# A change to a kernel

A Trainium2 kernel in raw Bass. Each change is traced through the code before it is run; then its result is given, and at the end why.

## The inputs

The reference program's inputs, by name, type and shape:

~~~text
x: float32 [8, 256, 128]
ctx_1024: float32 [8, 256, 128]
mask_BxSxS2_bf1: bool [8, 256, 256]
L0_attn_mem: float32 [64, 128]
L0_attn_wq: float32 [128, 128]
L0_attn_wk: float32 [128, 128]
L0_attn_wv: float32 [128, 128]
L0_attn_wo: float32 [128, 128]
L0_attn_w1: float32 [512, 128]
L0_attn_b1: float32 [512]
L0_attn_w2: float32 [128, 512]
L0_attn_b2: float32 [128]
L0_attn_lin1: float32 [128, 128]
L0_attn_lin2: float32 [128, 128]
L0_attn_alpha: float32 []
L0_attn_theta: float32 []
L0_xattn_wq: float32 [128, 128]
L0_xattn_bq: float32 [128]
L0_xattn_wk: float32 [128, 128]
L0_xattn_bk: float32 [128]
L0_xattn_wv: float32 [128, 128]
L0_xattn_bv: float32 [128]
L0_xattn_wo: float32 [128, 128]
L0_xattn_bo: float32 [128]
L0_ffn_router_w: float32 [8, 128]
L0_ffn_w1: float32 [8, 128, 512]
L0_ffn_w2: float32 [8, 512, 128]
L1_attn_W_Q: float32 [128, 128]
L1_attn_W_K: float32 [128, 128]
L1_attn_W_V: float32 [128, 128]
L1_xattn_igate_w: float32 [8, 384]
L1_xattn_igate_b: float32 [8]
L1_xattn_fgate_w: float32 [8, 384]
L1_xattn_fgate_b: float32 [8]
L1_xattn_out_w: float32 [128]
L1_ffn_gate_w: float32 [8, 128]
L1_ffn_gate_b: float32 [8]
L1_ffn_expert_w: float32 [8, 128, 128]
L1_ffn_expert_b: float32 [8, 128]
~~~

## The kernel

This version passes the check below. Parts that the changes do not touch are left out, as marked.

~~~python
from contextlib import ExitStack
import concourse.bass as bass
from concourse import mybir
F32 = mybir.dt.float32
BF16 = mybir.dt.bfloat16
U8 = mybir.dt.uint8
U32 = mybir.dt.uint32
ALU = mybir.AluOpType
ACT = mybir.ActivationFunctionType
AX = mybir.AxisListType
P = 128
B, S, D = 8, 256, 128
NB = 2
STEPS = B // NB
T = NB * S
NC = T // P
QC = S // P
M = 64
KW = M + S
HID = 512
FC = HID // P
H0, DH0 = 4, 32
WIN = 64
KB = P + WIN
H1, DH1 = 16, 8
E = 8
CAP = int(1.25 * B * S * 2 / E) + 1
TILES = 6
ROWS = 108
SLOTS = TILES * ROWS
HALF = SLOTS // 2
assert CAP <= SLOTS
PAIRS = 2 * NC
H2, DH2 = 8, 16
GR = NB * H2
EPS = 1e-5
NEG = -float(2 ** 100)
LOG_EXP = "natural_log_exp_and_others"
TERMS = [(0, 0), (0, 1), (0, 2), (1, 0), (1, 1), (2, 0)]
class Signal:
    def __init__(self, sem, per=1, primed=0, extra=0):
        self.sem, self.per, self.primed, self.extra = sem, per, primed, extra
    def count(self, step):
        return self.per + (self.extra if is_first(step) else 0)
    def at(self, step, n=None):
        n = self.count(step) if n is None else n
        return self.sem, self.before(step)[1] + n
    def before(self, step):
        return self.sem, step * self.per + self.primed + (0 if is_first(step) else self.extra)
    def prime(self, eng):
        eng.sem_inc(self.sem, self.primed)
def is_first(step):
    return isinstance(step, int) and step == 0
def wait_apart(eng, passed, sem, value):
    eng.wait_ge(sem, value)
    eng.sem_inc(passed.sem, 1)
class Chain:
    def __init__(self, eng, links, step):
        self.eng, self.links, self.step, self.n = eng, links, step, 0
    def link(self, ins, apart=None):
        self.n += 1
        ins.then_inc(self.links.sem, 1)
        if apart:
            wait_apart(self.eng, apart, *self.links.at(self.step, self.n))
        else:
            self.eng.wait_ge(*self.links.at(self.step, self.n))
    def mark(self, ins):
        self.n += 1
        ins.then_inc(self.links.sem, 1)
        return self.n
    def wait(self, n):
        self.eng.wait_ge(*self.links.at(self.step, n))
    def close(self):
        assert self.n == self.links.count(self.step), (self.links.sem, self.n)
def decoder_kernel(nc, a, out, parts_dram):
    with ExitStack() as ctx:
        def sb(name, shape, dt=F32, scope=ctx):
            return scope.enter_context(nc.sbuf_tensor(name, shape, dt))
        def signal(name, per=1, primed=0, extra=0):
            return Signal(ctx.enter_context(nc.semaphore(name)), per, primed, extra)
        bank = [ctx.enter_context(nc.psum_tensor(f"bank{i}", [P, 512], F32)) for i in range(8)]
# ... lines 82 to 127 left out
        load_w = signal("load_w")
        passed = signal("passed")
        const_ready = signal("const_ready")
        zeros_made = signal("zeros_made", 6)
        masks_made = signal("masks_made", 11)
        sums_zero = signal("sums_zero")
        dve_pro = signal("dve_pro", 3)
        xin_loaded = signal("xin_loaded", 16)
# ... lines 136 to 145 left out
        NU = NB * QC
        MU_C = NB * H2
        scores_a = signal("scores_a", NU, extra=1)
        max_a = signal("max_a", NU, extra=1)
        exp_a = signal("exp_a", NU, extra=1)
        norm_a = signal("norm_a", NU, extra=1)
        pT_a = signal("pT_a", NU, extra=1)
        pTa_copied = signal("pTa_copied", NU, extra=1)
        pTb_copied = signal("pTb_copied", NU, extra=1)
        pv_a = signal("pv_a", NU, extra=1)
        oT_copied = signal("oT_copied", 1, extra=1)
        swa_ready = signal("swa_ready", 1, extra=1)
        vT_copied = signal("vT_copied", 1, extra=1)
        zT_a = signal("zT_a", FC, extra=1)
        z_copied = signal("z_copied", FC, extra=1)
        hT_a = signal("hT_a", FC, extra=FC)
        pred_a = signal("pred_a", 1)
        e_ready = signal("e_ready", 1)
        eT_tr = signal("eT_tr", 1)
        etok_copied = signal("etok_copied", 1, extra=1)
        zd_ready = signal("zd_ready", NC, extra=1)
        sg_ready = signal("sg_ready", NC, extra=1)
        dz_ready = signal("dz_ready", NC, extra=1)
        grads_ready = signal("grads_ready", NC, extra=1)
        grads_added = signal("grads_added", 1)
        dve_a = signal("dve_a", 2 * NU + 2 * NC, extra=2 + 1 + 2)
        upd_pe = signal("upd_pe")
        upd_dve = signal("upd_dve")
        updated = signal("updated")
        SR = 2 * DH1 * len(TERMS)
        ones16 = sb("ones16", [NB * H2, S])
        neg_pm = sb("neg_pm", [96, 2, S], BF16)
        fb_parts = sb("fb_parts", [96, E * P], BF16)
        stacks = ExitStack()
        q_stack = sb("q_stack", [SR, H1 // 2, T], BF16, scope=stacks)
        k_stack = sb("k_stack", [SR, H1 // 2, 2, T], BF16, scope=stacks)
        v_aug = sb("v_aug", [P, NC, H1, 32], scope=stacks)
        neg_max = sb("neg_max", [96, 2, S], BF16, scope=stacks)
        x_in = sb("x_in", [P, NC, P], scope=stacks)
        xT_in = sb("xT_in", [P, T], scope=stacks)
        ctxT = sb("ctxT", [P, T], scope=stacks)
        def counted_on(old, per):
            return Signal(old.sem, per, primed=old.before(STEPS)[1])
        b_x_loaded = signal("b_x_loaded", 32)
        ctxT_loaded = signal("ctxT_loaded", 16)
        masks_loaded = signal("masks_loaded", 32)
# ... lines 192 to 216 left out
        q_stacked = signal("q_stacked", 16 * len(TERMS))
        k_stacked = signal("k_stacked", 16 * 12)
        v_aug_ready = signal("v_aug_ready")
        XU = NB * H1
        s_ready = signal("s_ready", XU)
        s_read = signal("s_read", XU)
        MG = XU // 8
        AHEAD = 14
        mx_tr = signal("mx_tr", MG)
        neg_max_ready = signal("neg_max_ready", MG)
        sT_ready = signal("sT_ready", XU)
        exp_ready = signal("exp_ready", XU)
        G = 4
        pv_ready = signal("pv_ready", NB * G)
        o_copied = signal("o_copied", NB * 2)
        o_tr = signal("o_tr", NB)
        o_tok_ready = signal("o_tok_ready", NB)
        o_tok_tr = signal("o_tok_tr")
        o_T_ready = signal("o_T_ready")
        wo_ready = signal("wo_ready")
        x_plus = signal("x_plus")
        x_summed = signal("x_summed")
        var_m = signal("var_m", NB)
        rstd_m = signal("rstd_m", 2 * NB)
        x_norm_m = signal("x_norm_m", NC)
        x_tr_m = signal("x_tr_m", NB)
        xt_m = counted_on(scores_a, NB)
        r_scored = signal("r_scored")
        share_diff = signal("share_diff")
        share_exp = signal("share_exp")
        picked = signal("picked")
        ranks = signal("ranks")
        slots_zero = signal("slots_zero", 16 * E)
        slots_ready = counted_on(max_a, 1)
        x_twice = counted_on(exp_a, 1)
        scattered = signal("scattered", 16 * PAIRS)
        rows_loaded = [signal(f"rows_loaded{j}", 16) for j in range(2)]
        rows_tr = counted_on(norm_a, 2)
        rowsT_ready = counted_on(pT_a, 2)
        up_ready = signal("up_ready", 2 * FC)
        he_ready = signal("he_ready", 2 * FC)
        down_ready = signal("down_ready", 2)
        rows_out = counted_on(pTa_copied, 2)
# ... lines 260 to 301 left out
        MU = NB * H2
        DEEP = 3
# ... lines 304 to 318 left out
        FU = len(f_units)
# ... lines 320 to 347 left out
        zs = sb("zs", [P, FC, T + M], scope=scope_a)
        dz_sum = sb("dz_sum", [P, HID], scope=scope_a)
        stage = ExitStack()
        qT = sb("qT", [P, T], scope=stage)
# ... lines 352 to 354 left out
        probsT_b = sb("probsT_b", [WIN, 2, H0 * P], scope=stage)
# ... lines 356 to 359 left out
        sl = sb("sl", [P, 2, HID], scope=stage)
        dz = sb("dz", [P, 2, HID], scope=stage)
        stage.close()
        scope_a.close()
# ... lines 364 to 422 left out
        X = sb("X", [P, 2, NC, P], scope=scope_c)
        XT = sb("XT", [P, 2, T], scope=scope_c)
        Y = sb("Y", [P, NC, P], scope=scope_c)
        R = sb("R", [P, NC, P], scope=scope_c)
# ... lines 427 to 474 left out
        expert_in = nc.dram_tensor("expert_in", (E * SLOTS + PAIRS * P, D), F32, kind="Internal").ap()
        expert_out = nc.dram_tensor("expert_out", (E * SLOTS, D), F32, kind="Internal").ap()
        block = ctx.enter_context(nc.Block())
        units = [(b, c) for b in range(NB) for c in range(QC)] + [(0, None)]
        def chunks(i):
            return NC + (1 if is_first(i) else 0)
        def s_banks(u):
            return (bank[5], bank[6]) if u % 2 == 0 else (bank[0], bank[2])
        v_banks = (bank[4], bank[7])
        def zd_banks(c):
            return (bank[5], bank[4])[c % 2], (bank[6], bank[2], bank[7])[c % 3]
        def q_bank(n):
            return bank[4 + n % 4] if n < 12 else (bank[4], bank[5], bank[2])[n % 3]
        def e_bank(n):
            return bank[4 + n % 2]
        def c_bank(n):
            return bank[6 + n % 2]
# ... lines 492 to 494 left out
        def k_bank(n):
            return bank[6 + n % 2] if n < 20 else bank[4 + n % 4]
# ... lines 497 to 528 left out
        def of_heads(n, part):
            return parts_dram[n, part].rearrange("(p f) t -> f p t", f=2 * DH1)
        @block.sync
        def _(sp):
            for dst, src in first_w:
                sp.dma_start(dst, src).then_inc(first_loaded.sem, 16)
            def load_xin(i):
                sp.dma_start(xin[:, :, M:KW], a["xT"][:, bass.ds(i * T, T)].rearrange("d (b t) -> d b t", b=NB)).then_inc(xin_loaded.sem, 16)
            def load_xtok(i):
                sp.dma_start(xtok[:, 0:NC, :], a["x"].rearrange("b s d -> (b s) d")[bass.ds(i * T, T), :].rearrange("(c p) d -> p c d", p=P)).then_inc(xtok_loaded.sem, 16)
# ... lines 539 to 541 left out
            load_xtok(0)
            sp.wait_ge(*sums_zero.at(0))
            for dst, src in late_w:
                sp.dma_start(dst, src).then_inc(late_loaded.sem, 16)
            sp.wait_ge(*zeros_made.at(0))
            for e in range(E):
                sp.dma_start(expert_in[e * SLOTS:(e + 1) * SLOTS].rearrange("r d -> (r d)").rearrange("(p f) -> p f", p=P), no_rows[:]).then_inc(slots_zero.sem, 16)
            with sp.Fori(0, STEPS - 1) as i:
                sp.wait_ge(*zd_ready.before(i + 1))
                load_xin(i + 1)
                sp.wait_ge(*grads_ready.before(i + 1))
                load_xtok(i + 1)
            def load_x(i):
                rows_of = bass.ds(i * T, T)
                sp.dma_start(xT_in[:], a["xT"][:, rows_of]).then_inc(b_x_loaded.sem, 16)
                sp.dma_start(x_in[:], a["x"].rearrange("b s d -> (b s) d")[rows_of, :].rearrange("(c p) d -> p c d", p=P)).then_inc(b_x_loaded.sem, 16)
            def load_masks(i):
                rows_of = bass.ds(i * T, T)
                sp.dma_start(mask_q[:], a["mask_BxSxS2_bf1"].rearrange("b q k -> (b q) k")[rows_of, :].rearrange("(c p) k -> p c k", p=P)).then_inc(masks_loaded.sem, 16)
                sp.dma_start(mask_k[:], a["maskT"].rearrange("b k q -> (b k) q")[rows_of, :].rearrange("(c p) q -> p c q", p=P)).then_inc(masks_loaded.sem, 16)
            def load_ctxT(i):
                sp.dma_start(ctxT[:], a["ctxT"][:, bass.ds(i * T, T)]).then_inc(ctxT_loaded.sem, 16)
            def save_k(i):
                sp.wait_ge(*k_parts_ready.at(i))
                sp.dma_start(parts_dram[0].rearrange("j d t -> d j t"), k_parts[:]).then_inc(k_saved.sem, 16)
            def save_q(i):
                for j in range(3):
                    sp.wait_ge(*q_parts_ready.at(i, j + 1))
                    sp.dma_start(parts_dram[1, j], q_parts[:, j, :]).then_inc(q_saved[j].sem, 16)
            def stack_k(i):
                sp.wait_ge(*k_saved.at(i))
                for s in range(2):
                    for r, (_, part) in enumerate(TERMS):
                        lo = (2 * r + s) * DH1
                        sp.dma_start(k_stack[lo:lo + DH1, :, s, :], of_heads(0, part)[DH1 * s:DH1 * (s + 1)]).then_inc(k_stacked.sem, 16)
            def stack_q(i):
                for j in range(3):
                    sp.wait_ge(*q_saved[j].at(i))
                    for r in [r for r, term in enumerate(TERMS) if term[0] == j]:
                        sp.dma_start(q_stack[2 * DH1 * r:2 * DH1 * (r + 1)], of_heads(1, j)).then_inc(q_stacked.sem, 16)
# ... lines 582 to 589 left out
            def mix(i, following):
                if following:
# ... lines 592 to 594 left out
                    load_x(i + 1)
                    wait_apart(sp, passed, *masks_ready.at(i))
                    load_masks(i + 1)
                    save_k(i + 1)
# ... lines 599 to 601 left out
                    stack_q(i + 1)
            with sp.Fori(0, STEPS - 1) as i:
                mix(i, True)
            sp.wait_ge(*scattered.at(STEPS - 1))
            sp.wait_ge(*x_twice.at(STEPS - 1))
            def load_rows(e):
                sp.dma_start(rows[0:ROWS, e % 2], expert_in[e * SLOTS:(e + 1) * SLOTS].rearrange("(t p) d -> p t d", p=ROWS)).then_inc(rows_loaded[e % 2].sem, 16)
            for e in range(2):
                load_rows(e)
            def load_ctx(i):
                sp.dma_start(c_ctxT[:], a["ctxT"][:, bass.ds(i * T, T)]).then_inc(c_ctxT_loaded.sem, 16)
            def load_ctx_tok(i):
                sp.dma_start(ctx_tok[:], a["ctx_1024"].rearrange("b s d -> (b s) d")[bass.ds(i * T, T), :].rearrange("(c p) d -> p c d", p=P)).then_inc(ctx_tok_loaded.sem, 16)
            def load_kpad2(i):
                for h in range(H2):
                    r = slice(DH2 * h, DH2 * h + DH2)
                    sp.dma_start(kpad2[r, h, :], a["ctxT"][r, bass.ds(i * T, T)]).then_inc(kpad2_loaded.sem, 16)
# ... lines 619 to 629 left out
            def save(i):
                sp.dma_start(out.rearrange("b s d -> (b s) d")[bass.ds(i * T, T), :].rearrange("(c p) d -> p c d", p=P), Y[:]).then_inc(out_saved.sem, 16)
# ... lines 632 to 644 left out
            save(STEPS - 1)
            sp.wait_ge(*out_saved.before(STEPS))
        @block.gpsimd
        def _(pool):
            def select(made, tile, op, fill, base, pattern, channel):
                made.link(pool.affine_select(out=tile, in_=tile, compare_op=op, fill=fill, base=base,
                                             pattern=pattern, channel_multiplier=channel))
# ... lines 652 to 666 left out
            pool.memset(head_sel[:], 0.0)
            pool.memset(row_sel[:], 0.0)
            pool.memset(eps[:], EPS)
            pool.iota(iota_e[:], pattern=[[1, E]], base=0, channel_multiplier=0, allow_small_or_imprecise_dtypes=True)
            pool.iota(first_slot[:], pattern=[[SLOTS, E]], base=0, channel_multiplier=0, allow_small_or_imprecise_dtypes=True)
            pool.iota(trash[:], pattern=[[P, PAIRS]], base=E * SLOTS, channel_multiplier=1, allow_small_or_imprecise_dtypes=True)
            for t in (q_stack, k_stack, neg_max, neg_pm, v_aug, seen, fb_parts):
                pool.memset(t[:], 0.0)
            pool.memset(ones16[:], 1.0)
            made = Chain(pool, masks_made, 0)
            made.link(pool.memset(ones_b[:], 1.0))
            pool.memset(v_aug[:, :, :, DH1:DH1 + 1], 1.0)
            select(made, future_b[:], ALU.is_ge, NEG, 0, [[-1, P]], 1)
            select(made, past_b[:], ALU.is_ge, NEG, 0, [[1, P]], -1)
            select(made, before_b[:], ALU.is_gt, 0.0, 0, [[1, P]], -1)
            for part in range(3):
                rows = slice(32 * part, 32 * part + H1)
                select(made, head_sel[rows], ALU.not_equal, 1.0, 0, [[-1, H1], [0, P]], 1)
                select(made, row_sel[32 * part:32 * part + 1], ALU.not_equal, 1.0, 0, [[0, P]], 1)
            made.link(pool.tensor_copy(ident_b[:], ident[:]))
            made.close()
            def residual(i):
                pool.wait_ge(*x_norm_h.at(i))
                pool.tensor_tensor(x_res[:], X1, x_bo_rows[:].unsqueeze(1).to_broadcast([P, NC, P]), ALU.add).then_inc(x_plus.sem, 1)
            def split_k(i):
                pool.wait_ge(*kh_ready.at(i))
                pool_chain = Chain(pool, pool_b, i)
                pool_chain.link(pool.tensor_tensor(kr[:], kf[:], k_parts[:, 0, :], ALU.subtract), passed)
                pool_chain.link(pool.tensor_copy(k_parts[:, 1, :], kr[:]))
                pool.tensor_tensor(k_parts[:, 2, :], kr[:], k_parts[:, 1, :], ALU.subtract).then_inc(k_parts_ready.sem, 1)
                pool_chain.close()
            def masks(i):
                wait_apart(pool, passed, *masks_loaded.at(i))
                pool.tensor_scalar(add_q[:], mask_q[:], -1.0, -NEG, ALU.add, ALU.mult)
                pool.tensor_scalar(add_k[:], mask_k[:], -1.0, -NEG, ALU.add, ALU.mult).then_inc(masks_ready.sem, 1)
            def mix(i, following):
                if following:
                    split_k(i + 1)
                    wait_apart(pool, passed, *sT_ready.at(i))
                    masks(i + 1)
                pool.wait_ge(*x_norm_m.at(i))
                pool.tensor_tensor(vT_all[:, bass.ds(i * T, T)], Xm[:].rearrange("p c d -> p (c d)"), Xm[:].rearrange("p c d -> p (c d)"), ALU.add).then_inc(x_twice.sem, 1)
                if following:
                    residual(i + 1)
                wait_apart(pool, passed, *slots_ready.at(i))
                for n in range(PAIRS):
                    pool.indirect_dma_start(expert_in, bass.IndirectOffsetOnAxis(slot_i[:, n:n + 1], 0), Xm[:, n % NC, :], None).then_inc(scattered.sem, 16)
# ... lines 714 to 716 left out
            pool.wait_ge(*slots_zero.at(0))
            with pool.Fori(0, STEPS - 1) as i:
                mix(i, True)
            mix(STEPS - 1, False)
# ... lines 721 to 725 left out
            def gather(i):
                wait_apart(pool, passed, *spots_ready.at(i))
                for b in range(NB):
                    for n in [j * NC + b * QC + c for j in range(2) for c in range(QC)]:
                        pool.indirect_dma_start(pair_rows[:, n, :], None, expert_out, bass.IndirectOffsetOnAxis(spot_i[:, n:n + 1], 0)).then_inc(gathered[b].sem, 16)
            def context_values(i):
                if i > 0:
                    pool.wait_ge(*pv2_ready.at(i - 1))
                wait_apart(pool, passed, *ctx_tok_loaded.at(i))
                pool.tensor_scalar(v2_aug[:, :, :, 0:DH2], ctx_tok[:].rearrange("p c (h d) -> p c h d", h=H2), float(DH2) ** -0.5, None, ALU.mult).then_inc(v2_ready.sem, 1)
            def keep_past(i):
                for n in range(MU):
                    wait_apart(pool, passed, *decay_made.at(i, n + 1))
                    blocks = decay[:, n % DEEP, :].rearrange("p (k q) -> p k q", q=P)[:, 0:3:2, :]
                    pool.affine_select(out=blocks, in_=blocks, compare_op=ALU.is_ge, fill=0.0, base=0,
                                       pattern=[[0, 2], [1, P]], channel_multiplier=-1).then_inc(decay_ready.sem, 1)
# ... lines 742 to 755 left out
        def _(pe):
# ... lines 757 to 762 left out
            def swa_and_gradients(i):
                nu, last_c = chunks(i), chunks(i) - 1
                pe.wait_ge(*xin_loaded.at(i))
                pe.matmul(bank[5][:], w["L0_attn_wqT"][:], xin[:, :, M:KW], start=True, stop=True)
# ... lines 767 to 788 left out
                def transposes(u):
# ... lines 790 to 792 left out
                    else:
                        pe.wait_ge(*pTa_copied.at(i, u))
                        pe.wait_ge(*pTb_copied.at(i, u))
                    wait_apart(pe, passed, *norm_a.at(i, u + 1))
                    s = u % 2
                    for h in range(H0):
# ... lines 799 to 804 left out
                def outputs(u):
                    b, c = units[u]
                    s = u % 2
                    pe.wait_ge(*pTb_copied.at(i, u + 1))
                    wait_apart(pe, passed, *pTa_copied.at(i, u + 1))
                    if c is None:
                        pe.wait_ge(*z_copied.at(i, FC))
# ... lines 812 to 822 left out
                scores(0)
                if not is_first(i):
                    pe.wait_ge(*grads_added.before(i))
                scores(1)
                for u in range(nu):
# ... lines 828 to 831 left out
                    if u == 0:
                        pe.wait_ge(load_w.sem, 16 * len(loads_w))
                    elif u < FC:
                        pe.wait_ge(*z_copied.at(i, u))
                    if u < FC:
# ... lines 837 to 839 left out
                pe.matmul(bank[0][:], w["L0_attn_woT"][:], oT[:, 0:T], start=True, stop=True).then_inc(swa_ready.sem, 1)
                if is_first(i):
                    pe.matmul(bank[2][:, 0:M], w["L0_attn_woT"][:], oT[:, T:T + M], start=True, stop=True).then_inc(swa_ready.sem, 1)
                    for k in range(FC):
# ... lines 844 to 846 left out
                for k in range(FC):
                    last = pe.matmul(bank[3][:], w2T[:, k, :], hT[:, k, 0:T], start=(k == 0), stop=(k == FC - 1))
                if is_first(i):
                    for k in range(FC):
                        last = pe.matmul(bank[4][:, 0:M], w2T[:, k, :], hT[:, k, T:T + M], start=(k == 0), stop=(k == FC - 1))
                last.then_inc(pred_a.sem, 1)
                pe.wait_ge(*e_ready.at(i))
                for c in range(NC):
                    last = pe.transpose(bank[7][:, c * P:(c + 1) * P], eT[:, c * P:(c + 1) * P], ident[:])
                if is_first(i):
                    last = pe.transpose(bank[1][0:M, 0:P], eT[:, T:T + M], ident[:])
                last.then_inc(eT_tr.sem, 1)
                pe.wait_ge(*vT_copied.at(i))
                pe.wait_ge(*etok_copied.at(i))
                def z_and_dh(c):
                    n = P if c < NC else M
                    zb, db = zd_banks(c)
                    if c >= 3:
                        pe.wait_ge(*dz_ready.at(i, c - 2))
                    if c >= 2:
                        pe.wait_ge(*sg_ready.at(i, c - 1))
                    cols = slice(c * P, c * P + n)
                    for k in range(FC):
                        pe.transpose(zb[0:n, k * P:(k + 1) * P], zs[:, k, cols], ident[:])
                    pe.matmul(db[0:n], eT[:, c * P:c * P + n], w2[:], start=True, stop=True).then_inc(zd_ready.sem, 1)
                if is_first(i):
                    pe.wait_ge(*z_copied.at(i))
                for c in range(3):
                    z_and_dh(c)
                pe.wait_ge(*xtok_loaded.at(i))
                for c in range(last_c + 1):
                    n, s = (P if c < NC else M), c % 2
                    pe.wait_ge(*dz_ready.at(i, c + 1))
                    pe.matmul(bank[0][:], xtok[0:n, c, :], dz[0:n, s], start=(c == 0), stop=(c == last_c))
                    pe.matmul(bank[1][:, 0:1], etok[0:n, c, :], ones[0:n, 0:1], start=(c == 0), stop=(c == last_c), skip_group_check=True)
                    pe.matmul(bank[3][:], etok[0:n, c, :], ht[0:n, s], start=(c == 0), stop=(c == last_c)).then_inc(grads_ready.sem, 1)
                    if c + 3 <= last_c:
                        z_and_dh(c + 3)
            swa_and_gradients(0)
            with pe.Fori(0, STEPS - 1) as i:
                swa_and_gradients(i + 1)
            pe.wait_ge(*grads_added.before(STEPS))
            for k in range(FC):
                pe.matmul(bank[5][:, k:k + 1], dz_sum[:, k * P:(k + 1) * P], ones[:, 0:1], start=True, stop=True)
            for k in range(FC):
                last = pe.transpose(bank[4][:, k * P:(k + 1) * P], grad2[:, k * P:(k + 1) * P], ident[:])
            last.then_inc(upd_pe.sem, 1)
            def head(i, n):
                if n < FC:
                    if n == 0:
                        pe.wait_ge(*b_x_loaded.at(i))
                        pe.wait_ge(*kf_ready.at(i))
                    else:
                        pe.wait_ge(*hT_b.at(i, n))
                    pe.matmul(bank[1][:], w1T_new[:, n * P:(n + 1) * P], xT_in[:], start=True, stop=True).then_inc(zT_b.sem, 1)
                if n == 4:
                    pe.wait_ge(*hT_b.at(i))
                    pe.matmul(bank[1][:], w["L0_attn_lin1T"][:], vT_all[:, bass.ds(i * T, T)], start=True, stop=True).then_inc(lin1.sem, 1)
                if n == 5:
                    pe.wait_ge(*g_ready.at(i, 1))
                    for k in range(FC):
                        last = pe.matmul(bank[1][:], w2T_new[:, k, :], hT[:, k, 0:T], start=(k == 0), stop=(k == FC - 1))
                    last.then_inc(out_mem.sem, 1)
                if n == 6:
# ... lines 911 to 925 left out
            def keys(i):
                pe.wait_ge(*ctxT_loaded.at(i))
                pe.matmul(bank[1][:], w["L0_xattn_wkT"][:], ctxT[:], start=True, stop=True).then_inc(k_b.sem, 1)
            def values_of(i):
                for c in range(NC):
                    last = pe.matmul(bank[5][:, c * P:(c + 1) * P], ctxT[:, c * P:(c + 1) * P], w["L0_xattn_wvT"][:], start=True, stop=True)
                last.then_inc(v_b.sem, 1)
            early = {0: "keys", 2: 0, 4: 1, 6: 2, 8: 3, 10: 4, 12: 5}
            later = {4: 6, 9: 7, 17: 8, 20: 9}
            def mix(i, following):
# ... lines 936 to 939 left out
                def scores_q(n):
                    b, h = n // H1, n % H1
                    if n >= 4 and n != 14:
                        pe.wait_ge(*s_read.at(i, n - 3 if n < 14 else n - 2))
                    for c in range(QC):
                        last = pe.matmul(q_bank(n)[:, c * S:(c + 1) * S],
                                         q_stack[:, h // 2, b * S + c * P:b * S + (c + 1) * P],
                                         k_stack[:, h // 2, h % 2, b * S:(b + 1) * S], start=True, stop=True)
                    last.then_inc(s_ready.sem, 1)
                def maxima_T(m):
                    pe.wait_ge(*s_read.at(i, 8 * (m + 1)))
                    if m > 0:
                        pe.wait_ge(*neg_max_ready.at(i, m))
                    for c in range(QC):
                        last = pe.transpose(bank[3][0:8, c * P:(c + 1) * P], mx[:, c, 8 * (m % 2):8 * (m % 2) + 8], ident[:])
                    last.then_inc(mx_tr.sem, 1)
                def scores_k(n):
# ... lines 957 to 959 left out
                    if n < 2:
                        pe.wait_ge(*s_read.at(i, n + 11))
                    elif n < 20:
                        pe.wait_ge(*exp_ready.at(i, n - 1))
                    else:
# ... lines 965 to 974 left out
                def values(b, g):
                    pe.wait_ge(*exp_ready.at(i, b * H1 + 4 * g + 4))
                    if g % 2 == 0 and (b > 0 or g > 0):
                        pe.wait_ge(*o_copied.at(i, 2 * b + g // 2))
                    for c in range(QC):
                        for j in range(4):
                            last = pe.matmul(bank[0][32 * j:32 * j + 32, (g % 2) * S:(g % 2 + 1) * S],
                                             v_aug[:, b * QC + c, 4 * g + j, :], pT[:, g % 2, j, c, :],
                                             start=(c == 0), stop=(c == QC - 1))
                    last.then_inc(pv_ready.sem, 1)
                def outputs_T(b):
                    pe.wait_ge(*o_copied.at(i, 2 * b + 2))
                    if b > 0:
                        pe.wait_ge(*o_tok_ready.at(i, b))
                    for g in range(G):
                        for c in range(QC):
                            last = pe.transpose(bank[2 + c][:, g * P:(g + 1) * P], o_heads[:, g, c * P:(c + 1) * P], ident[:])
                    last.then_inc(o_tr.sem, 1)
                for n in range(AHEAD):
# ... lines 994 to 996 left out
                    if following and n in early:
                        if n == 0:
                            keys(i + 1)
                        else:
                            head(i + 1, early[n])
                pe.wait_ge(*slots_ready.before(i))
                for g in range(NB * G + 1):
                    for n in range(4 * g, min(4 * g + 4, XU)):
# ... lines 1005 to 1048 left out
            def experts():
                def to_columns(e):
                    pe.wait_ge(*rows_loaded[e % 2].at(e // 2))
                    for half in range(2):
                        if e > 0:
                            pe.wait_ge(*rowsT_ready.at(e - 1, half + 1))
                        for t in range(TILES // 2):
                            last = pe.transpose(bank[half][:, t * ROWS:(t + 1) * ROWS], rows[0:ROWS, e % 2, half * (TILES // 2) + t, :], ident[0:ROWS, 0:ROWS])
                        last.then_inc(rows_tr.sem, 1)
                def up(e):
                    for k in range(FC):
                        for half in range(2):
                            n = 2 * k + half
                            if k == 0:
                                pe.wait_ge(*rowsT_ready.at(e, half + 1))
                            if n >= 4:
                                pe.wait_ge(*he_ready.at(e, n - 3))
                            elif e > 0:
                                pe.wait_ge(*he_ready.at(e - 1, n + 5))
                            pe.matmul(bank[4 + n % 4][:, 0:HALF], moe_w1[:, e, k * P:(k + 1) * P], rowsT[:, e % 2, half * HALF:(half + 1) * HALF],
                                      start=True, stop=True).then_inc(up_ready.sem, 1)
                def down(e):
                    pe.wait_ge(*he_ready.at(e))
                    for part in range(2):
                        if e > 0:
                            pe.wait_ge(*rows_out.at(e - 1, part + 1))
                        for t in range(TILES // 2):
                            col = (part * (TILES // 2) + t) * ROWS
                            for k in range(FC):
                                last = pe.matmul(bank[2 + part][0:ROWS, t * P:(t + 1) * P], he[:, e % 2, k, col:col + ROWS], moe_w2[:, e, k, :],
                                                 start=(k == 0), stop=(k == FC - 1))
                        last.then_inc(down_ready.sem, 1)
# ... lines 1081 to 1088 left out
            def first(i, n):
# ... lines 1090 to 1145 left out
                if n == 8:
                    wait_apart(pe, passed, *pm_ready.at(i))
                    for c in range(QC):
                        pe.transpose(bank[0][:, c * GR:(c + 1) * GR], ga[:, c * P:(c + 1) * P], ident[0:GR, 0:GR])
# ... lines 1150 to 1152 left out
            def gate_products(i, j):
                for b in range(NB):
                    src = XT[:, i % 2, b * S:(b + 1) * S] if j == 0 else c_ctxT[:, b * S:(b + 1) * S]
                    last = pe.matmul(bank[1][0:32 + NB * H2, 0:S], gates_w[:, b, j, :], src,
                                     start=(j == 1 and b == 0), stop=(j == 0 and b == NB - 1))
                return last
            def second(i, following):
                par = i % 2
                def decays(n):
                    if n >= 2:
                        pe.wait_ge(*decay_made.at(i, n - 1))
                    pe.matmul(e_bank(n)[:, 0:S], head_sel[:, n, :], neg_pm[:, par, :], start=True, stop=True).then_inc(eu_ready.sem, 1)
                def context_scores(n):
                    b, h = n // H2, n % H2
                    if n >= 2:
                        pe.wait_ge(*c_ready.at(i, n - 1))
                    for lo, q0, width, c in ((0, b * S, S, 0), (S, b * S + P, P, 1)):
                        last = pe.matmul(c_bank(n)[:, lo:lo + width], kpad2[:, h, b * S + c * P:b * S + (c + 1) * P],
                                         XT[:, par, q0:q0 + width], start=True, stop=True)
                    last.then_inc(cs_ready.sem, 1)
                def mixed(n):
                    b, g = n // 2, n % 2
                    pe.wait_ge(*c_ready.at(i, 4 * n + 4))
                    for c, lo, q0, width in ((0, 0, 0, S), (1, S, P, P)):
                        for j in range(4):
                            last = pe.matmul(bank[2 + b][32 * j:32 * j + 32, g * S + q0:g * S + q0 + width],
                                             v2_aug[:, b * QC + c, 4 * g + j, :], cT[:, g, j, lo:lo + width],
                                             start=(c == 0), stop=(c == 1))
                    last.then_inc(pv2_ready.sem, 1)
                def back_to_tokens(b):
                    pe.wait_ge(*o5_copied.at(i, b + 1))
                    for c in range(QC):
                        for g in range(2):
                            last = pe.transpose(bank[2 + b][:, (c * 2 + g) * P:(c * 2 + g + 1) * P], o5[:, b, g, c * P:(c + 1) * P], ident[:])
                    last.then_inc(o5_tr.sem, 1)
# ... lines 1188 to 1247 left out
        def _(act):
            act.wait_ge(*mem_qk.at(0))
            act.copy(qT_mem[:], bank[1][:, 0:M]).then_inc(mem_q_done.sem, 1)
            def swa_and_gradients(i):
# ... lines 1252 to 1261 left out
                def exponentials(u):
                    n, keys, s = (M, M, u % 2) if units[u][1] is None else (P, KB, u % 2)
                    act.wait_ge(*max_a.at(i, u + 1))
                    for h in range(H0):
                        last = act.activation(probs[0:n, s, h, 0:keys], probs[0:n, s, h, 0:keys], ACT.Exp,
                                              bias=stats[0:n, s, 4 + h:5 + h], scale=float(DH0) ** -0.5,
                                              accum_out=stats[0:n, s, 8 + h:9 + h])
                    last.then_inc(exp_a.sem, 1)
# ... lines 1270 to 1291 left out
                if is_first(i):
# ... lines 1293 to 1297 left out
                    for k in range(FC):
                        act.activation(hT[:, k, T:T + M], zs[:, k, T:T + M], ACT.Silu).then_inc(hT_a.sem, 1)
                if is_first(i):
                    act.wait_ge(*swa_ready.at(i))
                    act.copy(vT_mem[:], bank[2][:, 0:M]).then_inc(vT_copied.sem, 1)
                act.wait_ge(*eT_tr.at(i))
                act.copy(etok[:, 0:NC, :], bank[7][:].rearrange("p (c d) -> p c d", c=NC)).then_inc(etok_copied.sem, 1)
                if is_first(i):
                    act.copy(etok[0:M, NC, :], bank[1][0:M, 0:P]).then_inc(etok_copied.sem, 1)
                for c in range(chunks(i)):
                    n, s = (P if c < NC else M), c % 2
                    act.wait_ge(*zd_ready.at(i, c + 1))
                    if c >= 2:
                        act.wait_ge(*dz_ready.at(i, c - 1))
                        act.wait_ge(*grads_ready.at(i, c - 1))
                    act.activation(th[0:n, s], zd_banks(c)[0][0:n], ACT.Tanh, scale=0.5)
                    act.activation(ht[0:n, s], zd_banks(c)[0][0:n], ACT.Silu).then_inc(sg_ready.sem, 1)
            swa_and_gradients(0)
            with act.Fori(0, STEPS - 1) as i:
                swa_and_gradients(i + 1)
            def head(i, n):
# ... lines 1319 to 1337 left out
            def keys(i):
                act.wait_ge(*k_b.at(i))
                act.activation(kf[:], bank[1][:], ACT.Identity, bias=x_bk[:, 0:1]).then_inc(kf_ready.sem, 1)
                act.wait_ge(*kf_ready.at(i))
                act.copy(k_parts[:, 0, :], kf[:]).then_inc(kh_ready.sem, 1)
            def roots(mean_var, log, root, var, done, at):
                for b in range(NB):
                    cc = slice(b * QC, (b + 1) * QC)
                    act.wait_ge(*at(var, b + 1))
                    act.activation(log[:, cc], mean_var[:, cc, 1], ACT.Ln, bias=eps[:, 0:1]).then_inc(done.sem, 1)
                    act.wait_ge(*at(done, 2 * b + 1))
                    act.activation(root[:, cc], log[:, cc], ACT.Exp, scale=-0.5).then_inc(done.sem, 1)
            later = {5: 6, 13: 7, 18: 8}
            def mix(i, following):
                def copy_outputs(b, half):
                    act.wait_ge(*pv_ready.at(i, b * G + 2 * half + 2))
                    if b > 0 and half == 0:
                        act.wait_ge(*o_tr.at(i, b))
                    act.copy(o_heads[:, 2 * half:2 * half + 2, :], bank[0][:].rearrange("p (g q) -> p g q", g=2)).then_inc(o_copied.sem, 1)
# ... lines 1357 to 1370 left out
                copy_outputs(1, 1)
                if not following:
                    act.preload_act_table_set(LOG_EXP)
                act.wait_ge(*o_tok_tr.at(i))
# ... lines 1375 to 1381 left out
            def experts():
                for e in range(E):
                    for n in range(2 * FC):
                        k, half = n // 2, n % 2
                        act.wait_ge(*up_ready.at(e, n + 1))
                        if n == 0 and e >= 2:
                            act.wait_ge(*down_ready.at(e - 2))
                        act.activation(he[:, e % 2, k, half * HALF:(half + 1) * HALF], bank[4 + n % 4][:, 0:HALF], ACT.Silu).then_inc(he_ready.sem, 1)
            def root(mean_var, log, out, var, done, i, half=0):
                act.wait_ge(*var.at(i, var.per * (half + 1) // (done.per // 2)))
                act.activation(log[:], mean_var[:, :, 1], ACT.Ln, bias=eps[:, 0:1]).then_inc(done.sem, 1)
                act.wait_ge(*done.at(i, 2 * half + 1))
                act.activation(out[:], log[:], ACT.Exp, scale=-0.5).then_inc(done.sem, 1)
# ... lines 1395 to 1436 left out
                def copy_mixed(b):
                    act.wait_ge(*pv2_ready.at(i, 2 * b + 2))
                    act.copy(o5[:, b], bank[2 + b][:].rearrange("p (g q) -> p g q", g=2)).then_inc(o5_copied.sem, 1)
# ... lines 1440 to 1482 left out
            for n in range(9):
                head(0, n)
            with act.Fori(0, STEPS - 1) as i:
                mix(i, True)
            mix(STEPS - 1, False)
# ... lines 1488 to 1497 left out
        def _(dve):
            for t in (gates_w, grad_b, grad1, grad2, dz_sum):
                last = dve.memset(t[:], 0.0)
            last.then_inc(sums_zero.sem, 1)
            dve.wait_ge(*zeros_made.at(0, 1))
            dve.wait_ge(*mem_q_done.at(0))
# ... lines 1504 to 1509 left out
            def swa_and_gradients(i):
                nu = chunks(i)
                chain = Chain(dve, dve_a, i)
                dve.wait_ge(*qk_ready.at(i))
# ... lines 1514 to 1516 left out
                def maxima(u):
                    b, c = units[u]
                    n, keys, s = (M, M, u % 2) if c is None else (P, KB, u % 2)
                    if u >= 2:
                        dve.wait_ge(*pT_a.at(i, u - 1))
                    wait_apart(dve, passed, *scores_a.at(i, u + 1))
                    mask = mem_mask if c is None else window
                    for h in range(H0):
# ... lines 1525 to 1529 left out
                def normalise(u):
                    n, keys, s = (M, M, u % 2) if units[u][1] is None else (P, KB, u % 2)
                    dve.wait_ge(*exp_a.at(i, u + 1))
                    chain.link(dve.reciprocal(stats[0:n, s, 12:16], stats[0:n, s, 8:12]))
                    dve.tensor_tensor(probs[0:n, s, :, 0:keys], probs[0:n, s, :, 0:keys],
                                      stats[0:n, s, 12:16].unsqueeze(2).to_broadcast([n, H0, keys]), ALU.mult).then_inc(norm_a.sem, 1)
# ... lines 1536 to 1542 left out
                        dve.memset(probsT_b[:, s, 0:1], 0.0).then_inc(pTb_copied.sem, 1)
                    else:
                        dve.tensor_copy(probsT_b[:, s], bank[4][0:WIN]).then_inc(pTb_copied.sem, 1)
                    if u + 2 < nu:
                        maxima(u + 2)
                    if u + 1 < nu:
                        normalise(u + 1)
                dve.wait_ge(*swa_ready.at(i, 1))
                dve.tensor_copy(vT_all[:, bass.ds(i * T, T)], bank[0][:]).then_inc(vT_copied.sem, 1)
                dve.wait_ge(*vT_copied.at(i))
                dve.wait_ge(*pred_a.at(i))
                last = dve.scalar_tensor_tensor(eT[:, 0:T], bank[3][:], b2[:, 0:1], vT_all[:, bass.ds(i * T, T)], ALU.add, ALU.subtract)
                if is_first(i):
                    chain.link(dve.scalar_tensor_tensor(eT[:, T:T + M], bank[4][:, 0:M], b2[:, 0:1], vT_mem[:], ALU.add, ALU.subtract))
                    last = dve.tensor_scalar(eT[:, T:T + M], eT[:, T:T + M], float(B), None, ALU.mult)
                last.then_inc(e_ready.sem, 1)
                for c in range(chunks(i)):
                    n, s = (P if c < NC else M), c % 2
                    dve.wait_ge(*sg_ready.at(i, c + 1))
                    if c >= 2:
                        dve.wait_ge(*grads_ready.at(i, c - 1))
                    chain.link(dve.scalar_tensor_tensor(sl[0:n, s], ht[0:n, s], -1.0, th[0:n, s], ALU.add, ALU.mult))
                    chain.link(dve.tensor_tensor(sl[0:n, s], ht[0:n, s], sl[0:n, s], ALU.subtract))
                    dve.scalar_tensor_tensor(dz[0:n, s], sl[0:n, s], 1.0, zd_banks(c)[1][0:n], ALU.add, ALU.mult).then_inc(dz_ready.sem, 1)
                    dve.wait_ge(*dz_ready.at(i, c + 1))
                    dve.tensor_tensor(dz_sum[0:n], dz_sum[0:n], dz[0:n, s], ALU.add)
                dve.wait_ge(*grads_ready.at(i))
                dve.tensor_tensor(grad_b[:], grad_b[:], bank[1][:, 0:1], ALU.add)
                dve.tensor_tensor(grad1[:], grad1[:], bank[0][:], ALU.add)
                dve.tensor_tensor(grad2[:], grad2[:], bank[3][:], ALU.add).then_inc(grads_added.sem, 1)
                chain.close()
            swa_and_gradients(0)
            dve.tensor_scalar(rate[:, 2:3], rate[:, 0:1], -1.0, 1.0, ALU.mult, ALU.add)
            dve.tensor_scalar(rate[:, 3:4], rate[:, 1:2], -1.0, None, ALU.mult)
            dve.tensor_scalar(rate[:, 4:5], rate[:, 1:2], -0.5, None, ALU.mult).then_inc(upd_dve.sem, 1)
            dve.wait_ge(upd_dve.sem, 1)
            pairs = [(w1T_new[:], w1T[:], grad1[:], 4), (b2_new[:], b2[:], grad_b[:], 3), (b1_new[:], b1[:], bank[5][:, 0:FC], 4),
                     (w2T_new[:].rearrange("p k d -> p (k d)"), w2T[:].rearrange("p k d -> p (k d)"), bank[4][:], 3)]
            for new, old, grad, step_of in pairs:
                last = dve.tensor_scalar(new, old, rate[:, 2:3], None, ALU.mult)
            last.then_inc(upd_dve.sem, 1)
            with dve.Fori(0, STEPS - 1) as i:
                swa_and_gradients(i + 1)
            dve.wait_ge(upd_dve.sem, 2)
            dve.wait_ge(*grads_added.before(STEPS))
            for n, (new, old, grad, step_of) in enumerate(pairs):
                if n == 2:
                    dve.wait_ge(*upd_pe.at(0))
                last = dve.scalar_tensor_tensor(new, grad, rate[:, step_of:step_of + 1], new, ALU.mult, ALU.add)
# ... lines 1592 to 1600 left out
            def statistics(chain, x, st, m, ready, parts=NB, done=None):
# ... lines 1602 to 1609 left out
                for p in range(parts):
                    wait_apart(dve, passed, *chain.links.at(chain.step, marks[p]))
                    for c in part[p]:
                        last = dve.bn_aggr(m[:, c, :], st[:, c, :])
# ... lines 1614 to 1644 left out
            def values(i):
                dve.wait_ge(*v_b.at(i))
                dve.tensor_tensor(v_aug[:, :, :, 0:DH1], bank[5][:].rearrange("p (c h d) -> p c h d", c=NC, h=H1),
                                  x_bv_rows[:].rearrange("p (h d) -> p h d", h=H1).unsqueeze(1).to_broadcast([P, NC, H1, DH1]), ALU.add).then_inc(v_aug_ready.sem, 1)
            later = {13: 4, 16: 5, 20: 6, 25: 7, 29: 8}
            def mix(i, following):
# ... lines 1651 to 1653 left out
                def negated(m):
                    dve.wait_ge(*mx_tr.at(i, m + 1))
                    if m >= 2:
                        dve.wait_ge(*sT_ready.at(i, 8 * (m - 1)))
                    mt, dst = bank[3][0:8, 0:S], neg_max[:, m % 2]
                    chain.link(dve.tensor_scalar(dst[0:8], mt, -1.0, None, ALU.mult))
                    chain.link(dve.scalar_tensor_tensor(neg_r[:], mt, -1.0, dst[0:8], ALU.mult, ALU.subtract))
                    chain.link(dve.tensor_copy(neg_m[:], neg_r[:]))
                    dve.tensor_copy(dst[32:40], neg_m[:])
                    dve.tensor_tensor(dst[64:72], neg_r[:], neg_m[:], ALU.subtract).then_inc(neg_max_ready.sem, 1)
                for n in range(XU):
                    b, h = n // H1, n % H1
                    wait_apart(dve, passed, *s_ready.at(i, n + 1))
                    for c in range(QC):
                        sc = q_bank(n)[:, c * S:(c + 1) * S]
# ... lines 1669 to 1697 left out
                statistics(chain, Rm, bn_m, mv_m, var_m, done=done)
                dve.wait_ge(*scattered.before(i))
                dve.wait_ge(*x_twice.before(i))
                for b in range(NB):
                    dve.wait_ge(*rstd_m.at(i, 2 * (b + 1)))
                    for c in range(b * QC, (b + 1) * QC):
                        dve.tensor_scalar(Xm[:, c, :], Rm[:, c, :], mv_m[:, c, 0:1], recip_m[:, c:c + 1], ALU.subtract, ALU.mult).then_inc(x_norm_m.sem, 1)
                dve.wait_ge(*r_scored.at(i))
                chain.link(dve.tensor_copy(logits[:], bank[0][:, 0:NC * E].rearrange("p (c e) -> p c e", c=NC)), passed)
                for c in range(NC):
                    last = dve.max(top[:, c, :], logits[:, c, :])
                chain.link(last, passed)
                for c in range(NC):
                    last = dve.max_index(top_i[:, c, :], top[:, c, :], logits[:, c, :])
# ... lines 1712 to 1743 left out
                def columns(e):
                    for half in range(2):
                        dve.wait_ge(*rows_tr.at(e, half + 1))
                        if e >= 2:
                            dve.wait_ge(*up_ready.at(e - 2))
                        dve.tensor_copy(rowsT[:, e % 2, half * HALF:(half + 1) * HALF], bank[half][:, 0:HALF]).then_inc(rowsT_ready.sem, 1)
                def rows_of(e):
                    for part in range(2):
                        dve.wait_ge(*down_ready.at(e, part + 1))
                        if e >= 2:
                            dve.wait_ge(*rows_saved[e % 2].at(e // 2 - 1))
                        t = slice(part * (TILES // 2), (part + 1) * (TILES // 2))
                        dve.tensor_copy(rows_y[0:ROWS, e % 2, t, :], bank[2 + part][0:ROWS, 0:TILES // 2 * P].rearrange("p (t d) -> p t d", d=P)).then_inc(rows_out.sem, 1)
# ... lines 1757 to 1761 left out
            def spots(i):
                dve.tensor_copy(spot_i[:], spots_all[:, bass.ds(i * PAIRS, PAIRS)]).then_inc(spots_ready.sem, 1)
            def first(i, n, chain):
                par = i % 2
                if n == 0:
                    chain.link(dve.tensor_copy(pair_gate[:], gates_all[:, i * PAIRS:(i + 1) * PAIRS]))
                    for b in range(NB):
# ... lines 1769 to 1780 left out
                        for c in range(b * QC, (b + 1) * QC):
                            wait_apart(dve, passed, *chain.links.at(chain.step, marks[c]))
                            last = dve.bn_aggr(mv[:, c, :], bn[:, c, :])
                        last.then_inc(var_1.sem, 1)
# ... lines 1785 to 1833 left out
            def output(i):
                dve.wait_ge(*rstd_5.at(i))
                if i > 0:
                    dve.wait_ge(*out_saved.at(i - 1))
                for c in range(NC):
                    dve.tensor_scalar(Y[:, c, :], R[:, c, :], mv_2[:, c, 0:1], rstd_2[:, c:c + 1], ALU.subtract, ALU.mult).then_inc(norm_5.sem, 1)
# ... lines 1840 to 1954 left out
_TRANSPOSED = {"L0_attn_" + n + "T": "L0_attn_" + n for n in ("wq", "wk", "wv", "wo", "lin1", "lin2", "w1", "w2", "mem")}
# ... lines 1956 to 1958 left out
_PLAIN = ["x", "ctx_1024", "mask_BxSxS2_bf1", "L0_attn_mem", "L0_attn_w2", "L0_attn_b1", "L0_attn_b2",
# ... lines 1960 to 1962 left out
def kernel(**inputs):
# ... lines 1964 to 1979 left out
    for name, value in laid.items():
        value = _np.ascontiguousarray(value)
        arrays[f"in_{name}_dram"] = value
        args[name] = nc.dram_tensor(f"in_{name}_dram", value.shape, _mybir.dt.from_np(value.dtype), kind="ExternalInput").ap()
    out = nc.dram_tensor("out_0_dram", (B, S, D), _mybir.dt.float32, kind="ExternalOutput").ap()
    parts_dram = nc.dram_tensor("parts_dram", (2, 3, D, T), _mybir.dt.bfloat16, kind="Internal").ap()
# ... lines 1986 to 1989 left out
~~~

## The check

Each version is built for the chip and then run in the instruction-level simulator with its race detector on. The run must end, and the outputs must be finite and agree with the reference within bounds. A version can fail by a data race, a semaphore race, a deadlock, NaN or inf, wrong values, a read of memory that it has not written, or a refusal by the build. The simulator fills memory that was never written with NaN and refuses most reads of bytes that still belong to an earlier tile.

## Change 1, to the kernel above

~~~diff
--- before.py
+++ after.py
@@ -167,6 +167,7 @@
         sg_ready = signal("sg_ready", NC, extra=1)
         dz_ready = signal("dz_ready", NC, extra=1)
         grads_ready = signal("grads_ready", NC, extra=1)
+        dz_added = signal("dz_added", NC, extra=1)
         grads_added = signal("grads_added", 1)
         dve_a = signal("dve_a", 2 * NU + 2 * NC, extra=2 + 1 + 2)
         upd_pe = signal("upd_pe")
@@ -235,7 +236,6 @@
         o_T_ready = signal("o_T_ready")
         wo_ready = signal("wo_ready")
         x_plus = signal("x_plus")
-        x_summed = signal("x_summed")
         var_m = signal("var_m", NB)
         rstd_m = signal("rstd_m", 2 * NB)
         x_norm_m = signal("x_norm_m", NC)
@@ -685,6 +685,19 @@
                 select(made, row_sel[32 * part:32 * part + 1], ALU.not_equal, 1.0, 0, [[0, P]], 1)
             made.link(pool.tensor_copy(ident_b[:], ident[:]))
             made.close()
+            def sum_dz(i):
+                for c in range(chunks(i)):
+                    n, s = (P if c < NC else M), c % 2
+                    wait_apart(pool, passed, *dz_ready.at(i, c + 1))
+                    if c > 0:
+                        pool.wait_ge(*dz_added.at(i, c))
+                    elif not is_first(i):
+                        pool.wait_ge(*dz_added.before(i))
+                    pool.tensor_tensor(dz_sum[0:n], dz_sum[0:n], dz[0:n, s], ALU.add).then_inc(dz_added.sem, 1)
+            pool.wait_ge(*sums_zero.at(0))
+            sum_dz(0)
+            with pool.Fori(0, STEPS - 1) as i:
+                sum_dz(i + 1)
             def residual(i):
                 pool.wait_ge(*x_norm_h.at(i))
                 pool.tensor_tensor(x_res[:], X1, x_bo_rows[:].unsqueeze(1).to_broadcast([P, NC, P]), ALU.add).then_inc(x_plus.sem, 1)
@@ -886,6 +899,7 @@
             with pe.Fori(0, STEPS - 1) as i:
                 swa_and_gradients(i + 1)
             pe.wait_ge(*grads_added.before(STEPS))
+            pe.wait_ge(*dz_added.before(STEPS))
             for k in range(FC):
                 pe.matmul(bank[5][:, k:k + 1], dz_sum[:, k * P:(k + 1) * P], ones[:, 0:1], start=True, stop=True)
             for k in range(FC):
@@ -1561,11 +1575,10 @@
                     dve.wait_ge(*sg_ready.at(i, c + 1))
                     if c >= 2:
                         dve.wait_ge(*grads_ready.at(i, c - 1))
+                        dve.wait_ge(*dz_added.at(i, c - 1))
                     chain.link(dve.scalar_tensor_tensor(sl[0:n, s], ht[0:n, s], -1.0, th[0:n, s], ALU.add, ALU.mult))
                     chain.link(dve.tensor_tensor(sl[0:n, s], ht[0:n, s], sl[0:n, s], ALU.subtract))
                     dve.scalar_tensor_tensor(dz[0:n, s], sl[0:n, s], 1.0, zd_banks(c)[1][0:n], ALU.add, ALU.mult).then_inc(dz_ready.sem, 1)
-                    dve.wait_ge(*dz_ready.at(i, c + 1))
-                    dve.tensor_tensor(dz_sum[0:n], dz_sum[0:n], dz[0:n, s], ALU.add)
                 dve.wait_ge(*grads_ready.at(i))
                 dve.tensor_tensor(grad_b[:], grad_b[:], bank[1][:, 0:1], ALU.add)
                 dve.tensor_tensor(grad1[:], grad1[:], bank[0][:], ALU.add)
~~~

### Trace

1. The hunks, in order.
   - Signals: `dz_added` is added (per NC, extra 1) and `x_summed` goes, so the semaphore total is unchanged.
   - Pool: `sum_dz` is defined and run for all steps after `made.close()`. It reads `dz` and reads and writes `dz_sum`.
   - PE: one wait on `dz_added.before(STEPS)` is added before `dz_sum` is read.
   - DVE: the add into `dz_sum` and its `dz_ready` wait go. A `dz_added` wait appears for `c >= 2`.

2. Name check. Does anything still use `x_summed`? No printed line does. Parts of `mix` and other bodies are left out, so they are not judged here. `chunks` is defined before the block in the enclosing function, so pool can call it. `dz`, `dz_sum` and `sums_zero` are also in reach.

3. Counts. NB = 2, S = 256, T = 512, so NC = 4 and STEPS = 4. Step 0 runs five chunks and each later step four.
   - `dz_added.at(0, n)` is n, from 1 to 5.
   - `before(1)` is 4 + 1 = 5, `before(2)` is 9, and `before(4)` is 17.
   - Pool increments 5 + 3·4 = 17 times, so the PE wait is met exactly at the end.
   - In the loop `i + 1` is not a Python int, so `is_first` is false and four chunks run, as on DVE.

4. First values. Could `dz_sum` be read before it is cleared? DVE's memset loop ends with `last.then_inc(sums_zero.sem, 1)`, and `dz_sum` is the tile of that last memset. Pool issues `pool.wait_ge(*sums_zero.at(0))` before `sum_dz(0)`. The increment rides on the very instruction that clears those bytes.

5. Operands. The pool add takes two SBUF F32 tiles and an SBUF output, with shape [128, 512] or [64, 512]. GpSimd has no PSUM path, and neither `dz` nor `dz_sum` is in PSUM. Both operands start at partition 0. The form is legal.

6. Pool against itself. Each add reads what the previous one wrote. For `c > 0` there is `pool.wait_ge(*dz_added.at(i, c))`, which is the completion of the previous chunk. For c = 0 of a later step there is `dz_added.before(i)`: 5 in step 1, 9 in step 2. The accumulation is serial, and 64 rows in chunk 4 of step 0 leave the rest untouched, as intended.

7. Can the new waits make a cycle?
   - DVE at c = 2 of step 0 waits `dz_added` ≥ 1. Pool's add 0 needs `dz_ready` ≥ 1, which DVE has already issued at c = 0.
   - At c = 4 DVE waits for 3, and pool's third add needs `dz_ready` ≥ 3, from c = 2.
   - In step 1, c = 2 waits 6, supplied by pool after `dz_ready` ≥ 6 from c = 0.
   - The later pool work (`split_k`, `masks`, `residual`) now starts after all sums. Printed phase A waits name only pool work that precedes `sum_dz`, the zero and mask constants. No cycle is visible.

8. The removed `dve.wait_ge(*dz_ready.at(i, c + 1))`. Did it guard other things?
   - The op writing `dz` reads `sl[0:n, s]`, and the next chunk uses the other slot.
   - At c + 2, DVE first waits `grads_ready.at(i, c + 1)`. PE raises that after its own `dz_ready` wait for chunk c, so `sl` and `dz` of chunk c are finished.
   - At a step's end `dve.wait_ge(*grads_ready.at(i))` covers every chunk in the same way.

9. Reuse of `dz` inside a step. `dz` has two slots, `s = c % 2`. At c = 2 of step 0, DVE writes slot 0, which add 0 reads, and it waits `dz_added.at(0, 1)` = 1. At c = 3 it waits 2, and at c = 4 it waits 3. These order the adds of chunks 0, 1 and 2 before the writes.

10. Reuse of `dz` across steps. What orders step 1's writes after pool's reads of step 0?
    - In step 0, chunk 3 lies in slot 1 and chunk 4 in slot 0. Pool's adds for them raise `dz_added` to 4 and 5.
    - DVE's last `dz_added` wait in step 0 is the value 3, at c = 4.
    - In step 1, c = 0 writes `dz[0:128, 0]` and c = 1 writes `dz[0:128, 1]`. Both skip the guard, because it stands under `if c >= 2`. The first wait that covers the tail is at c = 2: `dz_added.at(1, 1)` = 6.

11. Could another path close it? DVE's end-of-step `grads_ready.at(0)` comes from PE, whose matmul reads `dz` alongside pool. PE waits `dz_ready`, not `dz_added`, until after the loop. ACT's printed `sg_ready` path waits `dz_ready`, `zd_ready` and `grads_ready`; SP's loop waits `zd_ready` and `grads_ready`. None waits on pool's sum. Some lines of `swa_and_gradients` are left out, but `dz_added` is new in this diff and the diff adds waits on it only in pool, PE after the loop, and DVE under `c >= 2`. Nothing raised by pool after an add reaches DVE before c = 2.

12. The same gap recurs. Before step 2, chunks 2 and 3 of step 1 (values 8 and 9) are in slots 0 and 1, while DVE has waited only for 7. The big picture in the Trainium skill states that engines run in parallel and synchronise only through semaphores, so a long stretch of phase A work between the two accesses gives distance in time but no order.

13. After the loops. PE waits 17 before reading `dz_sum`, so the final read is ordered. Later tiles overlaying phase A memory depend on lines left out and are not decided here.

14. Weighing. Counts, first values, operand legality and the handshake within a step hold. The fault is the write of `dz` slots 0 and 1 by DVE at the start of steps 1 to 3 against pool's reads for the last two chunks of the step before. No semaphore orders them on any schedule, although by timing the values would probably come out right. The forecast is a report from the race detector on `dz`, met first at step 1, chunk 0.

Verdict before the run: it fails with a data race (chance of passing: 13 in 100).

### Result

The version failed with a data race.

~~~text
RaceCondition: Single-core race (core 0)
WRITE(probsT_b) without proper synchronization with prior op READ(dz) which is Pool instruction #48, but this WRITE is only synchronized with Pool instructions through #47.
Prior Instruction I-433 :  PL TensorTensor wait:S[dz_added]>=3 out=[dt.float32@dz_sum_set:[[512, 128], [1, 512]]] in=[dt.float32@dz_sum_set:[[512, 128], [1, 512]], dt.float32@dz_set+512:[[1024, 128], [1, 512]]] op=AluOpType.add  update:S[dz_added]++1
Current Instruction I-5356 : DVE TensorCopy wait:S[pT_a]>=R[DVE_tmp_5323] out=[dt.float32@probsT_b_set:[[1024, 64], [1, 512]]] in=[dt.float32@bank4_set:[[512, 64], [1, 512]]]  update:S[pTb_copied]++1
~~~

## Trying a fix

Step 10 found the missing order. Pool #48 is step 0's chunk 3 add (`dz_added` >= 3, `dz` slot 1), while DVE's last wait, also 3, covers #47. The colliding writer is `probsT_b`, likely sharing `dz`'s bytes, so DVE must wait `dz_added.at(i)` before `grads_added`, which gates later users.

~~~diff
--- before.py
+++ after.py
@@ -1581,4 +1581,5 @@
                     dve.scalar_tensor_tensor(dz[0:n, s], sl[0:n, s], 1.0, zd_banks(c)[1][0:n], ALU.add, ALU.mult).then_inc(dz_ready.sem, 1)
                 dve.wait_ge(*grads_ready.at(i))
+                dve.wait_ge(*dz_added.at(i))
                 dve.tensor_tensor(grad_b[:], grad_b[:], bank[1][:, 0:1], ALU.add)
                 dve.tensor_tensor(grad1[:], grad1[:], bank[0][:], ALU.add)
~~~

DVE now waits for 5, 9, 13 and 17 before raising `grads_added`, the first increment that followed its own last add in the passing kernel. Writers ordered after that signal are therefore ordered after Pool's adds too. Pool needs only `dz_ready`, so no cycle arises, and no count or space changes. What remains is a tile written over `dz` slot 0 alone after step 3, ordered only by the last `dz_ready`. Chance of passing: 84 in 100.

The patched version passed the check.

The pass confirms that awaiting `dz_added.at(i)` before `grads_added` suffices in the simulator; the patched version was not run on a chip. It cures the fault: DVE's order behind Pool's last reads is supplied, and Pool keeps every `dz_sum` add. It gives up overlap of the last adds with the three gradient additions. The lines that place `probsT_b` over `dz` are left out; that the two share bytes is read from the message. No printed line shows another place to mend.

## Why change 1 failed

The rule, from the message and the Trainium skill's big picture, is that engines are ordered only by semaphores, and unsynced access to the same memory is a real hazard. In the passing kernel the adds stood on DVE itself, ahead of the increment of `grads_added`, so a wait on that increment, or on a later one of DVE's own, covered them with no wait for Pool. The values on a chip could be wrong if Pool lags; that was not run.

The trace in hindsight. The verdict, a data race, was right. Steps 10 and 11 decided it, and the counts 5, 9, 17, 6 and 7 recount correctly.

Step 14 is false in "met first at step 1, chunk 0": the message meets the fault earlier, at a write of another tile. Step 13 left overlaid tiles undecided, because lines are left out; it considered only tiles after the loops, while the message shows an overlay inside phase A. The rewrite of `dz` that the trace named is unordered too; the patched version's one wait closes both.

To carry over. When a read moves from the engine that later rewrites a looped buffer to another engine, check that the last trips' reads are ordered before the next step's first write, to that buffer and to any tile sharing its bytes.
